# A change to a kernel

A Trainium2 kernel in raw Bass. Each change is traced through the code before it is run; then its result is given, and at the end why.

## The inputs

From the reference program:

~~~python
kernel_name = 'mk_adaln_d1_jaxref_r8_e18a4b'
~~~

The reference program's inputs, by name, type and shape:

~~~text
L0_attn_x: float32 [2, 1024, 256]
L0_attn_Wq: float32 [256, 256]
L0_attn_Wk: float32 [256, 256]
L0_attn_Wv: float32 [256, 256]
L0_attn_Wg1: float32 [256, 16]
L0_attn_Wg2: float32 [16, 256]
L0_attn_bg2: float32 [256]
L0_attn_Wgate: float32 [256, 256]
L0_attn_norm_w: float32 [16]
L0_attn_Wo: float32 [256, 256]
L0_ffn_gate_w: float32 [8, 256]
L0_ffn_expert_fc1: float32 [8, 176, 256]
L0_ffn_expert_fc2: float32 [8, 176, 256]
L0_ffn_expert_proj: float32 [8, 256, 176]
L0_ffn_shared_fc1: float32 [704, 256]
L0_ffn_shared_fc2: float32 [704, 256]
L0_ffn_shared_proj: float32 [256, 704]
L0_ffn_shared_gate_w: float32 [1, 256]
L0_c: float32 [2, 256]
L0_wmod: float32 [256, 1536]
~~~

## The kernel

This version passes the check below. Parts that the changes do not touch are left out, as marked.

~~~python
from contextlib import ExitStack
import concourse.bass as bass
from concourse import mybir
F32 = mybir.dt.float32
U32 = mybir.dt.uint32
I32 = mybir.dt.int32
ALU = mybir.AluOpType
ACT = mybir.ActivationFunctionType
AX_X = mybir.AxisListType.X
P = 128
BATCH, SEQ, HID = 2, 1024, 256
HEADS, HEAD = 16, 16
CHUNK = 64
# ... lines 14 to 16 left out
NE, TOPK, FE, FS = 8, 2, 176, 704
TOK = BATCH * SEQ
KC = HID // P
NTILE = TOK // P
BLK = 512
NBLK = TOK // BLK
BPB = SEQ // BLK
TPB = BLK // P
CPB = BLK // CHUNK
NPAIR = P // 32
FTS = (FS + P - 1) // P
ETILES = 39
ESLOTS = 40
EGRP = 8
EPAIRS = (ETILES + 1) // 2
FE0 = P
FE1 = FE - FE0
ODD0 = P + CHUNK
EPW = ODD0 + FE
XPAIRS = EGRP // 2
ESTRIDE = TOK + P
SPARE = ESLOTS - TOPK * TOK // P
# ... lines 39 to 135 left out
def free_dims(ap, dims):
    return bass.AP(ap.tensor, ap.offset, [list(ap.ap[0])] + [list(d) for d in dims])
def adaln_moe(nc, x, cT, wmod, wq, wk, wv, wg1, wg2, bg2, wgate, norm_w, wo,
              router, e_up, e_down, s_up, s_down, out):
    with ExitStack() as ctx:
# ... lines 141 to 144 left out
        def sem(name):
            return ctx.enter_context(nc.semaphore(name))
        xs_dram = nc.dram_tensor("xs_sorted", (XS_ROWS, HX), F32, kind="Internal").ap()
        mod_dram = nc.dram_tensor("mod_rows", (BATCH, 4 * HID), F32, kind="Internal").ap()
        ys_dram = nc.dram_tensor("ys_tokens", (TOPK * TOK, HID), F32, kind="Internal").ap()
        work = [ps("work0", [P, 512]), ps("work1", [P, 512])]
# ... lines 151 to 153 left out
        xn = sb("xn", [P, TPB, HID])
        xn2 = sb("xn2", [P, TPB, HID])
        h2tok = sb("h2tok", [P, NTILE, HX])
        h2T = sb("h2T", [P, 2, KC, BLK])
# ... lines 158 to 161 left out
        h2T_of = [h2T[:, 0, :, :], h2T[:, 1, :, :], za[:, :, :], hT[:, :, :]]
        ktok = xn2[:, :, :].rearrange("p t (g c) -> p t g c", g=KC)
# ... lines 164 to 166 left out
        er_pos = sb("er_pos", [P, KC, BLK])
        hs = sb("hs", [P, FTS, BLK])
        arena = sb("arena", [P, 12288])
        taken = [0]
        def part(n):
            taken[0] += n
            assert taken[0] <= 12288
            return arena[:, taken[0] - n:taken[0]]
        qeo = part(KC * BLK * 2).rearrange("p (g c h l) -> p g c h l", g=KC, c=CPB, h=2)
        kh = part(KC * BLK).rearrange("p (g n) -> p g n", g=KC)
        qf = part(KC * BLK).rearrange("p (g n) -> p g n", g=KC)
        vpad = part(TPB * KC * NPAIR * 64).rearrange("p (t r w) -> p t r w", t=TPB, r=KC * NPAIR)
        tst = part(KC * CPB * 32).rearrange("p (g c n) -> p g c n", g=KC, c=CPB)
        atm = part(2 * NPAIR * 512).rearrange("p (a j n) -> p a j n", a=2, j=NPAIR)
        vpad_odd = part(2 * KC * NPAIR * 64).rearrange("p (t r w) -> p t r w", t=2, r=KC * NPAIR)
        wmod_sb = hs[:, :, :].rearrange("p f n -> p (f n)").rearrange("p (k n) -> p k n", k=KC)
        yin = arena[:, 0:NBLK * TOPK * TPB * HID].rearrange("p (q k t c) -> p q k t c", q=NBLK, k=TOPK, t=TPB)
# ... lines 184 to 190 stand in the diff
        esil = part(2 * EPW).rearrange("p (a n) -> p a n", a=2)
        gbase = sb("gbase", [P, KC, CPB])
        f_base = sb("f_base", [P, KC, CPB])
        f_last = sb("f_last", [P, KC, CPB])
        f_all = sb("f_all", [P, KC, CPB])
        decay = sb("decay", [P, KC, 32, CPB])
        kv_in = sb("kv_in", [P, KC, 32, CPB])
        state = sb("state", [P, 2, KC, 32, CPB])
        zero_row = state[:, :, :, :, :].rearrange("p a g v c -> p (a g v c)")[:, 0:HX]
        carry = sb("carry", [P, KC, 32])
        tmask = sb("tmask", [P, KC, CPB, 32])
        sq = sb("sq", [P, 2, 512])
        yT = sb("yT", [P, KC, BLK])
        sg = sb("sg", [P, 2, KC, BLK])
        tmp = sb("tmp", [P, 2, HID])
# ... lines 206 to 214 left out
        route = er_pos[:, :, :].rearrange("p k n -> p (k n)")
        onehot = [route[:, i * BLK:i * BLK + P].rearrange("p (k t e) -> p k t e", k=TOPK, t=NTH) for i in range(2)]
# ... lines 217 to 221 left out
        tge = sg[:, 1, 0, 0:ESLOTS * NE].rearrange("p (i e) -> p i e", e=NE)
        tgap = sg[:, 1, 1, 0:ESLOTS * NE].rearrange("p (i e) -> p i e", e=NE)
# ... lines 224 to 239 left out
        causal = sb("causal", [P, 2 * NPAIR, CHUNK])
        eps_c = sb("eps_c", [P, 1])
        iota_i = sb("iota_i", [P, ESLOTS], I32)
        iota_f = sb("iota_f", [P, ESLOTS])
# ... lines 244 to 251 left out
        topf = sb("topf", [P, TOPK, NTILE])
        sgate_e = sb("sgate_e", [P, NTILE])
        sgate = sb("sgate", [P, NTILE])
        dtop = sb("dtop", [P, NTILE, TOPK])
        psum_p = sb("psum_p", [P, NTILE])
        prec = sb("prec", [P, NTILE])
        pw = sb("pw", [P, NTILE, TOPK])
# ... lines 259 to 262 left out
        ntl = sb("ntl", [P, NE])
        tend = sb("tend", [P, NE])
        ebase = sb("ebase", [P, NE])
        gap = sb("gap", [P, NE])
        row_at = sb("row_at", [P, ESLOTS])
        row_u = sb("row_u", [P, ESLOTS], U32)
        end_u = sb("end_u", [P, NE], U32)
        pos = sb("pos", [P, TOPK, NTILE])
        pos_u = sb("pos_u", [P, TOPK, NTILE], U32)
        texp = sb("texp", [P, ESLOTS])
        texp_u = sb("texp_u", [P, ESLOTS], U32)
        texp1 = sb("texp1", [P, ESLOTS])
        tok_i = sb("tok_i", [P, NTILE], I32)
        second = sb("second", [P, XPAIRS, 2])
# ... lines 277 to 284 stand in the diff
                             "ld_wo", "ld_rout", "ld_sh", "ld_ex"))
        xs_zero = sem("xs_zero")
        ones_ready = sem("ones_ready")
        const_pool, ident_ready, zero_ready, kv_full = sem("const_pool"), sem("ident_ready"), sem("zero_ready"), sem("kv_full")
        modf_ready, mod_stored, ld_rows = sem("modf_ready"), sem("mod_stored"), sem("ld_rows")
        unit_full, modr_full, nmr_ready, ld_modr = sem("unit_full"), sem("modr_full"), sem("nmr_ready"), sem("ld_modr")
        dve_step, act_step, pool_step = sem("dve_step"), sem("act_step"), sem("pool_step")
        csil_ready, csilb_ready, modc_ready, modr_ready, rows_ready = (
            sem(n) for n in ("csil_ready", "csilb_ready", "modc_ready", "modr_ready", "rows_ready"))
        ln_var, ln_rstd = [sem("ln1_var"), sem("ln2_var")], [sem("ln1_rstd"), sem("ln2_rstd")]
        xn_ready, ht_ready, tt_ready = sem("xn_ready"), sem("ht_ready"), sem("tt_ready")
        zabs_done, zmin_done, zln_done = sem("zabs_done"), sem("zmin_done"), sem("zln_done")
        r_ready, gbase_ready = sem("r_ready"), sem("gbase_ready")
        neg_ready, pos_ready, fac_ready = sem("neg_ready"), sem("pos_ready"), sem("fac_ready")
        sg_ready, v_ready, kh_ready, qeo_ready, qf_ready = (
            sem(n) for n in ("sg_ready", "v_ready", "kh_ready", "qeo_ready", "qf_ready"))
        ktok_ready, kvin_ready, state_ready, decay_ready, tst_ready = (
            sem(n) for n in ("ktok_ready", "kvin_ready", "state_ready", "decay_ready", "tst_ready"))
        at_full, atm_ready, set_used = (sem(n) for n in ("at_full", "atm_ready", "set_used"))
        ms_full = sem("ms_full")
        sq_ready, mln_done, rms_ready, m_ready, y_ready = (
            sem(n) for n in ("sq_ready", "mln_done", "rms_ready", "m_ready", "y_ready"))
        woev_done, x1_ready, h2tok_ready, h2T_ready = (
            sem(n) for n in ("woev_done", "x1_ready", "h2tok_ready", "h2T_ready"))
        logit_ready, sge_ready, sgate_ready = sem("logit_ready"), sem("sge_ready"), sem("sgate_ready")
        silu_done, hs_ready, shev_done = sem("silu_done"), sem("hs_ready"), sem("shev_done")
        picked_ready, rank_full, rank_read, dlog_ready, pexp_ready, posu_ready, texp_ready = (
            sem(n) for n in ("picked_ready", "rank_full", "rank_read", "dlog_ready", "pexp_ready", "posu_ready",
                             "texp_ready"))
        xs_ready, ld_xt, xt_full, xT_ready, up_full, esilu_done, h_ready = (
            sem("xs_ready"), [sem(f"ld_xt{i}") for i in range(XPAIRS)], sem("xt_full"), sem("xT_ready"),
            sem("up_full"), sem("esilu_done"), sem("h_ready"))
        hTp_full, hTe_ready, down_full, y_out, ys_stored = (
            sem("hTp_full"), sem("hTe_ready"), sem("down_full"), sem("y_out"), [sem(f"ys_st{i}") for i in range(4)])
        weights_ready, row_ready, end_ready = sem("weights_ready"), sem("row_ready"), sem("end_ready")
        gain_ready, sdn_scaled = sem("gain_ready"), sem("sdn_scaled")
        rt_ready = sem("rt_ready")
        goal_ready, texp1_ready, odd_ready = sem("goal_ready"), sem("texp1_ready"), sem("odd_ready")
        ld_y = [sem(f"ld_y{i}") for i in range(NBLK)]
        comb_done, out_stored = sem("comb_done"), [sem(f"out_stored{i}") for i in range(TPB)]
        def v_rows(s, t):
            return vpad_odd[:, t] if t < 2 and s % 2 else vpad[:, t]
        def released(key):
            kind, blk, j = key
            return {
                "MODC": [(modc_ready, 2)],
                "XT": [(ht_ready, 2 * blk + j + 1)],
                "LR": [(tt_ready, blk + 1)],
                "Z": [(zabs_done, 2 * blk + j + 1), (zmin_done, 2 * blk + j + 1)],
                "G": [(sg_ready, 2 * blk + j + 1)],
                "V": [(v_ready, 2 * blk + j + 1)],
# ... lines 336 to 347 left out
        def bank(key):
            return (work + at_ps[2:] + at_ps[:2])[BANK_OF[key]]
# ... lines 350 to 362 left out
        def _(sp):
# ... lines 364 to 408 left out
            sp.dma_start(edn[:, 0, :, :], e_down[:, 0:FE0, :].rearrange("e p n -> p e n")).then_inc(ld_ex, 16)
            sp.dma_start(edn[0:FE1, 1, :, :], e_down[:, FE0:FE, :].rearrange("e p n -> p e n")).then_inc(ld_ex, 16)
            sp.dma_start(edn_odd, e_down[:, FE1:FE, :].rearrange("e p n -> p e n")).then_inc(ld_ex, 16)
# ... lines 412 to 417 left out
            rreg = [sp.alloc_register(f"row{u}") for u in range(EGRP)]
            sp.load(rreg, end_u[0:1, 0:NE])
            for r in rreg:
                end = sp.snap(r, min_val=0, max_val=XS_ROWS - P)
                sp.dma_start(xs_dram[bass.ds(end, P), :], zero_row).then_inc(xs_zero, 16)
            sp.wait_ge(row_ready, 1)
            sp.wait_ge(xs_zero, 16 * (SPARE // TPB + NE))
            sp.wait_ge(xs_ready, 16 * TOPK * NTILE)
            def load_tile(u):
                row = sp.snap(rreg[u], min_val=0, max_val=XS_ROWS - P)
                sp.dma_start(xt[:, u // 2, u % 2, :], xs_dram[bass.ds(row, P), :]).then_inc(ld_xt[u // 2], 16)
            sp.load(rreg, row_u[0:1, 0:EGRP])
            for u in range(EGRP):
                load_tile(u)
            with sp.Fori(0, ESLOTS // EGRP - 1) as grp:
                sp.load(rreg, row_u[0:1, bass.ds(grp * EGRP + EGRP, EGRP)])
                for u in range(EGRP):
                    if u % 2 == 0:
                        sp.wait_ge(xt_full, grp * EGRP + u + 2)
                        sp.wait_ge(goal_ready, grp * EGRP + u + 2)
                    load_tile(u)
            for j, s in enumerate(ys_stored):
                sp.wait_ge(s, 16 * len(range(j, ETILES, 4)))
            for q in range(NBLK):
                for k in range(TOPK):
                    r0 = k * TOK + q * BLK
                    sp.dma_start(yin[:, q, k, :, :], ys_dram[r0:r0 + BLK, :].rearrange("(t p) c -> p t c", p=P)
                                 ).then_inc(ld_y[q], 16)
            for t in range(NTILE):
                sp.wait_ge(comb_done, t + 1)
                sp.dma_start(out[t * P:(t + 1) * P, :], x_sb[:, t, :]).then_inc(out_stored[t % TPB], 16)
            for s in out_stored:
                sp.wait_ge(s, 16 * (NTILE // TPB))
        @block.gpsimd
        def _(pool):
            g = nc.gpsimd
            steps = Steps(pool, pool_step)
            g.memset(ones[:, :], 1.0).then_inc(ones_ready, 1)
            g.memset(wg1_sb[:, :, :], 0.0).then_inc(zero_ready, 1)
            g.memset(wg2_sb[:, :], 0.0).then_inc(zero_ready, 1)
# ... lines 458 to 464 left out
            for m in (tri, bd16, causal):
                steps.did(g.memset(m[:, :] if m is not causal else m[:, :, :], 1.0 if m is not bd16 else 1.0 / HEAD))
# ... lines 467 to 478 left out
            for e in range(2):
                half = causal[CHUNK * e:CHUNK * (e + 1), :, :]
                steps.sync()
                steps.did(g.affine_select(out=half, in_=half, compare_op=ALU.is_ge, fill=0.0,
                                          base=0, pattern=[[0, 2 * NPAIR], [1, CHUNK]], channel_multiplier=-1))
# ... lines 484 to 489 left out
            steps.did(g.memset(resets[:, :].rearrange("p (c l) -> p c l", l=CHUNK)[:, :, 0:1], 0.0))
            steps.did(g.iota(iota_i[:, :], [[1, ESLOTS]], base=0, channel_multiplier=0))
# ... lines 492 to 494 left out
            steps.did(g.memset(h2tok[:, :, X_TURN], float(TOK)))
# ... lines 496 to 499 left out
            for j in range(NPAIR):
                q = slice(32 * j, 32 * j + 32)
# ... lines 502 to 513 left out
            for s in range(NBLK + 1):
                if s >= 1:
                    b = s - 1
                    for e in range(2):
# ... lines 518 to 520 left out
                        m = sq[:, e, :].rearrange("p (g t l) -> p g t l", g=KC, t=TPB)
                        g.tensor_tensor(m, m, tokens_of_chunks(sg[:, b % 2, :, :], e), ALU.mult).then_inc(m_ready, 1)
                if s < NBLK:
# ... lines 524 to 540 left out
                    first = 1 if s % BPB == 0 else 0
# ... lines 542 to 544 left out
                    if not first:
# ... lines 546 to 552 left out
            for hf in range(2):
# ... lines 554 to 556 left out
                for n in range(TOPK * NTH):
                    k, t = n // NTH, hf * NTH + n % NTH
                    sent = hf * TOPK * NTH + n
                    if sent and sent % TRAIN == 0:
                        pool.wait_ge(xs_ready, 16 * sent)
                    g.indirect_dma_start(out=xs_dram, out_offset=bass.IndirectOffsetOnAxis(ap=pos_u[:, k, t:t + 1], axis=0),
                                         in_=h2tok[:, t, :], in_offset=None).then_inc(xs_ready, 16)
            pool.wait_ge(texp1_ready, 1)
            def goals(q):
                slot = q % XPAIRS
                pool.wait_ge(ld_xt[slot], 32 * (q // XPAIRS + 1))
                if q >= XPAIRS:
                    pool.wait_ge(y_out, 2 * (q - XPAIRS) + 2)
                for u in range(2):
                    steps.did(g.tensor_scalar(second[:, slot, u:u + 1], xt[:, slot, u, X_EXP:X_EXP + 1],
                                              texp1[:, 2 * q + u:2 * q + u + 1], None, ALU.is_equal))
                steps.sync()
                steps.did(g.tensor_tensor(turned[:, slot, :, :], xt[:, slot, :, X_TURN:X_NONE + 1],
                                          second[:, slot, :].unsqueeze(2).broadcast_to([P, 2, 3]), ALU.mult))
                steps.sync()
                g.tensor_tensor(goal[:, slot, :, :], turned[:, slot, :, :], xt[:, slot, :, X_TOK:X_BATCH + 1],
                                ALU.add).then_inc(goal_ready, 2)
                pool.wait_ge(goal_ready, 2 * q + 2)
                steps.did(g.tensor_scalar(goal_u[:, 2 * q:2 * q + 2], goal[:, slot, :, 0], float(NOWHERE), None, ALU.add))
                steps.sync()
            def put_rows(q):
                for u in range(min(2, ETILES - 2 * q)):
# ... lines 584 to 590 stand in the diff
            for q in range(EPAIRS):
                if q + 2 < EPAIRS:
                    goals(q + 2)
                put_rows(q)
        def hidden(u):
            return esil[:, (u // 2) % 2, (u % 2) * ODD0:(u % 2) * ODD0 + FE]
        def silu_up(act, a, blk, f):
            m = SH_F[f][1]
            if blk >= 1 and f == 0:
                wait_unit(act, ("SD", blk - 1, 1))
            wait_unit(act, ("SA", blk, f))
            if f < FTS - 1:
                a.activation(hs[0:m, f, :], bank(("SA", blk, f))[0:m, :], ACT.Silu).then_inc(silu_done, 1)
                return
            for jj in range(2):
                ins = a.activation(hs[jj * m:(jj + 1) * m, f, 0:BLK // 2],
# ... lines 607 to 609 left out
        def _(act):
# ... lines 611 to 629 left out
            def fill(s, place, part=slice(None)):
# ... lines 631 to 659 left out
            def x_rows(s):
                act.wait_ge(nmr_ready, s)
                for t in range(TPB):
                    ins = a.activation(xn[:, t, :], x_sb[:, s * TPB + t, :], ACT.Identity,
# ... lines 664 to 685 left out
            def gate_exps(s):
                for gr in range(KC):
                    a.activation(er_pos[:, gr, :], gk[:, gr, :], ACT.Exp, scale=1.0 / GATE_NORM).then_inc(pos_ready, 1)
# ... lines 689 to 692 left out
                a.activation(f_last[:, :, :], gk[:, :, :].rearrange("p g (c l) -> p g c l", c=CPB)[:, :, :, CHUNK - 1],
                             ACT.Exp, scale=1.0 / GATE_NORM).then_inc(fac_ready, 1)
            def out_squares(b):
                act.wait_ge(set_used, 2 * b + 2)
                for e in range(2):
                    if b >= 1:
                        act.wait_ge(y_ready, 2 * b)
                    a.activation(sq[:, e, :], o_ps[e][:, :], ACT.Square).then_inc(sq_ready, 1)
            def out_rms(b):
                for e in range(2):
                    act.wait_ge(ms_full, 2 * b + e + 1)
                    a.activation(sq[:, e, :], at_ps[e][:, :], ACT.Ln, bias=eps_c[:, 0:1]).then_inc(mln_done, 1)
                for e in range(2):
                    act.wait_ge(mln_done, 2 * b + e + 1)
                    a.activation(sq[:, e, :], sq[:, e, :], ACT.Exp, scale=-0.5).then_inc(rms_ready, 1)
            def weight_exps(hf):
                tl = slice(hf * NTH, (hf + 1) * NTH)
# ... lines 710 to 794 left out
            sgate_exp(NBLK - 1)
            weight_exps(1)
            silu_tables()
            fill(NBLK, "top2")
            fill(NBLK, "scatter", slice(0, -EARLY_UP))
            def evac_rows(i, u):
                act.wait_ge(xt_full, i + 1)
                a.activation(xT[:, u % 2, :], at_ps[u % 2][:, 0:KC * P], ACT.Copy).then_inc(xT_ready, 1)
            def expert_silu(i, u):
                act.wait_ge(up_full, i + 1)
                a.activation(hidden(u), at_ps[2 + u % 2][:, 0:FE], ACT.Silu).then_inc(esilu_done, 1)
            evac_rows(0, 0)
            evac_rows(1, 1)
            fill(NBLK, "scatter", slice(-EARLY_UP, None))
# ... lines 809 to 836 stand in the diff
            tl = slice(hf * NTH, (hf + 1) * NTH)
            steps.did(v.tensor_copy(topf[:, :, tl], top8i[:, tl, 0:TOPK].rearrange("p t k -> p k t")))
            steps.sync()
            for k in range(TOPK):
                steps.did(v.tensor_tensor(onehot[hf][:, k, :, :], iota_f[:, 0:NE].unsqueeze(1).broadcast_to([P, NTH, NE]),
                                          topf[:, k, tl].unsqueeze(2).broadcast_to([P, NTH, NE]), ALU.is_equal))
            steps.sync()
            v.tensor_tensor(picked[hf], onehot[hf][:, 0, :, :], onehot[hf][:, 1, :, :], ALU.add).then_inc(picked_ready, 1)
            v.tensor_tensor(dlog[hf], logits[:, tl, 0:NE], top8[:, tl, 0:1].broadcast_to([P, NTH, NE]),
                            ALU.subtract).then_inc(dlog_ready, 1)
            v.tensor_tensor(dtop[:, tl, :], top8[:, tl, 0:TOPK], top8[:, tl, 0:1].broadcast_to([P, NTH, TOPK]),
                            ALU.subtract).then_inc(dlog_ready, 1)
            steps.did(v.tensor_scalar(h2tok[:, tl, X_EXP], topf[:, 1, tl], 1.0, None, ALU.add))
        def token_weights(dve, v, steps, hf):
            tl = slice(hf * NTH, (hf + 1) * NTH)
# ... lines 852 to 856 left out
            steps.did(v.tensor_tensor(pw[:, tl, :], pw[:, tl, :], prec[:, tl].unsqueeze(2).broadcast_to([P, NTH, TOPK]), ALU.mult))
# ... lines 858 to 865 left out
        def positions(dve, v, steps, hf):
            dve.wait_ge(rank_read, 2 * hf + 2)
            tl = slice(hf * NTH, (hf + 1) * NTH)
# ... lines 869 to 879 left out
            for k in range(TOPK):
# ... lines 881 to 885 left out
        def tile_tables(dve, v, steps):
# ... lines 887 to 899 left out
            steps.did(v.tensor_tensor(tge[:, :, :], iota_f[:, :].unsqueeze(2).broadcast_to([P, ESLOTS, NE]),
                                      tend[:, :].unsqueeze(1).broadcast_to([P, ESLOTS, NE]), ALU.is_ge))
            steps.sync()
            steps.did(v.tensor_tensor(tgap[:, :, :], tge[:, :, :], gap[:, :].unsqueeze(1).broadcast_to([P, ESLOTS, NE]), ALU.mult))
# ... lines 904 to 914 left out
        def _(dve):
# ... lines 916 to 925 left out
            def ln_rows(which, n, dst, tile0, last_sem):
# ... lines 927 to 930 left out
                for t in range(TPB):
                    ins = v.tensor_scalar(dst[:, t, :], x_sb[:, tile0 + t, :], rstd[:, which, t:t + 1],
                                          nmr[:, which, t:t + 1], ALU.mult, ALU.add)
                    if last_sem is not None and t == TPB - 1:
# ... lines 935 to 941 left out
            ln_rows(0, 1, xn, 0, xn_ready)
# ... lines 943 to 1009 left out
            def fill(s, place, part=slice(None)):
# ... lines 1011 to 1016 left out
            def evac_logits(b):
                tl = slice(b * TPB, (b + 1) * TPB)
# ... lines 1019 to 1028 left out
            def sgate_of(b):
                tl = slice(b * TPB, (b + 1) * TPB)
# ... lines 1031 to 1062 left out
            def h2_rows(b):
                ln_rows(1, b + 1, xn2, b * TPB, None)
# ... lines 1065 to 1067 left out
                steps.did(v.tensor_tensor(xn2[:, :, :], xn2[:, :, :], bc[0], ALU.mult))
                steps.sync()
                v.tensor_tensor(ht, xn2[:, :, :], bc[1], ALU.add).then_inc(h2tok_ready, 1)
            def gated_out(b):
                if b == 0:
                    dve.wait_ge(ld_rows, 16 * BATCH)
                for e in range(2):
# ... lines 1075 to 1077 left out
                    v.tensor_tensor(yv, ov, sq[:, e, :].rearrange("p (g t l) -> p g t l", g=KC, t=TPB),
# ... lines 1079 to 1115 left out
            for s in range(NBLK + 1):
# ... lines 1117 to 1158 left out
                fill(s, "norm", slice(0, -1))
# ... lines 1160 to 1163 left out
                if s < NBLK:
                    for gr in range(KC):
                        wait_unit(dve, ("Q", s, gr))
                        dve.wait_ge(pos_ready, 2 * s + gr + 1)
                        for h_ in range(2):
                            v.scalar_tensor_tensor(
                                out=qeo[:, gr, :, h_, :], in0=bank(("Q", s, gr))[:, :].rearrange("p (c l) -> p c l", c=CPB),
                                scalar=qsel[:, h_:h_ + 1], in1=er_pos[:, gr, :].rearrange("p (c l) -> p c l", c=CPB),
# ... lines 1172 to 1174 left out
                if b >= 0:
                    gated_out(b)
                    fill(s, "norm", slice(-1, None))
# ... lines 1178 to 1193 left out
            evac_logits(NBLK - 1)
            top_two(NBLK - 1)
            sgate_of(NBLK - 1)
            pick_experts(dve, v, steps, 1)
            token_weights(dve, v, steps, 1)
            dve.wait_ge(rank_full, 1)
            copy_ranks(dve, v, 1, at_ps[1])
            positions(dve, v, steps, 1)
            tile_tables(dve, v, steps)
            fill(NBLK, "top2")
            fill(NBLK, "scatter")
            def expert_h(i, u):
                dve.wait_ge(esilu_done, i + 1)
                v.tensor_tensor(hidden(u), at_ps[2 + u % 2][:, FE:2 * FE], hidden(u), ALU.mult).then_inc(h_ready, 1)
            def evac_hT(q, w):
# ... lines 1209 to 1256 stand in the diff
                    dve.wait_ge(ld_y[t // TPB], 16 * TOPK)
                y0, y1 = (yin[:, t // TPB, k, t % TPB:t % TPB + 2, :] for k in range(TOPK))
                steps.did(v.tensor_tensor(y0, y0, y1, ALU.add))
                steps.sync()
                xv = x_sb[:, t:t + 2, :]
                if t >= NTILE - TPB:
                    steps.did(v.tensor_tensor(xv, y0, xv, ALU.add))
                else:
                    v.tensor_tensor(xv, y0, xv, ALU.add).then_inc(comb_done, 2)
            for f in range(EARLY_UP, FTS):
                mult_up(NBLK - 1, f)
                for n in {3: (0,), 4: (1, 2, 3), 5: (4, 5, 6)}.get(f, ()):
                    combine(n)
            combine(NTILE // 2 - 1)
            steps.sync()
            for jj in range(2):
                add_scaled_down(jj)
        def shared_up(pe, t_, begin, blk, f, kinds=("SA", "SB")):
# ... lines 1275 to 1291 left out
        def shared_down(pe, t_, begin, blk, between=lambda: None):
# ... lines 1293 to 1296 left out
            for jj in range(2):
                o.append(begin(("SD", blk, jj)))
                for t in range(2):
                    tk = slice((2 * jj + t) * P, (2 * jj + t + 1) * P)
                    for f in range(FTS - 1):
                        t_.matmul(o[jj][:, t * HID:(t + 1) * HID], hs[:, f, tk], sdn_sb[:, f, :],
                                  start=(t == 0 and f == 0), stop=False, skip_group_check=True)
# ... lines 1304 to 1306 left out
                elif jj == 0:
# ... lines 1308 to 1311 left out
        def short_rows(t_, o, order):
            for t, jj in order:
                r = slice(jj * FTAIL, (jj + 1) * FTAIL)
                ins = t_.matmul(o[jj][:, t * HID:(t + 1) * HID], hs[r, FTS - 1, t * P:(t + 1) * P],
                                sdn_sb[r, FTS - 1, :], start=False, stop=True, skip_group_check=True)
# ... lines 1317 to 1319 left out
        def _(pe):
# ... lines 1321 to 1346 left out
            def mod_rows():
                pe.wait_ge(csilb_ready, 1)
                pe.wait_ge(ld_modr, 16)
                for k in range(KC):
                    for w in range(4):
                        ins = t_.matmul(o_ps[0][32 * w:32 * w + 32, 0:HID], csil_b[:, k, :, :].rearrange("p b n -> p (b n)"),
                                        wmod_sb[:, k, (w + 2) * HID:(w + 3) * HID], start=(k == 0), stop=(k == KC - 1),
                                        skip_group_check=True)
                ins.then_inc(modr_full, 1)
            def score(n, q, j):
                tl, gr = q // KC, q % KC
                r = slice(32 * j, 32 * j + 32)
                for e in range(2):
                    c = 4 * (n % 2) + 2 * tl + e
                    ins = t_.matmul(at_ps[j][CHUNK * e:CHUNK * (e + 1), q * P:(q + 1) * P],
                                    kh[r, gr, c * CHUNK:(c + 1) * CHUNK],
# ... lines 1363 to 1382 left out
            def o_reg(gr, t):
                return slice((gr * TPB + t) * CHUNK, (gr * TPB + t + 1) * CHUNK)
            def from_state(b):
                opened = [False, False]
                for t in range(TPB):
                    for gr in range(KC):
                        for e in range(2):
                            c = 2 * t + e
                            if c > 0 or b % BPB > 0:
                                for j in range(NPAIR):
                                    r = slice(32 * j, 32 * j + 32)
                                    t_.matmul(o_ps[e][r, o_reg(gr, t)], tst[r, gr, c, :],
                                              qf[r, gr, c * CHUNK:(c + 1) * CHUNK],
                                              start=not opened[e], stop=False, skip_group_check=True)
                                opened[e] = True
            def from_chunk(b, n):
                pe.wait_ge(atm_ready, NPAIR * (n + 1))
                for tl in range(2):
                    t = 2 * (n % 2) + tl
                    for gr in range(KC):
                        for h in range(2):
                            q = (tl * KC + gr) * P + h * CHUNK
                            for e in range(2):
                                ks = slice(CHUNK * e, CHUNK * (e + 1))
                                for j in range(NPAIR):
                                    ins = t_.matmul(o_ps[e][32 * j:32 * j + 32, o_reg(gr, t)],
                                                    v_rows(b, t)[ks, gr * NPAIR + j, 32 * h:32 * h + 32],
                                                    atm[ks, n % 2, j, q:q + CHUNK],
                                                    start=False, stop=(h == 1), skip_group_check=True)
                ins.then_inc(set_used, 1)
            def fill(s, place, part=slice(None)):
# ... lines 1414 to 1425 left out
            def router(b):
                pe.wait_ge(h2T_ready, 2 * b + 2)
                o = begin(("RT", b, 0))
                for k in range(KC):
                    for t in range(TPB):
                        ins = t_.matmul(o[32 * t:32 * t + 32, 0:P], rout_sb[:, k, :], h2T_of[b][:, k, t * P:(t + 1) * P],
                                        start=(k == 0), stop=(k == KC - 1), skip_group_check=True)
# ... lines 1433 to 1443 left out
            def values(s, jj):
                o = begin(("V", s, jj))
                for t in range(2):
                    tk = slice((2 * jj + t) * P, (2 * jj + t + 1) * P)
# ... lines 1448 to 1451 left out
            def transpose_x(s):
                pe.wait_ge(xn_ready, s + 1)
                for k in range(KC):
                    o = begin(("XT", s, k))
                    for t in range(TPB):
                        ins = t_.transpose(o[:, t * P:(t + 1) * P], xn[:, t, k * P:(k + 1) * P], ident[:, :])
                    ins.then_inc(unit_full, 1)
            def low_rank(s):
                pe.wait_ge(ht_ready, 2 * s + 2)
                o = begin(("LR", s, 0))
                for gr in range(KC):
                    for k in range(KC):
                        r = slice(32 * (2 * gr + k), 32 * (2 * gr + k) + 32)
                        ins = t_.matmul(o[r, :], wg1_sb[:, k, :], hT[:, k, :], start=True, stop=True)
                ins.then_inc(unit_full, 1)
            def gate_logits(s):
                pe.wait_ge(tt_ready, s + 1)
                o = [begin(("Z", s, gr)) for gr in range(KC)]
                for gr in range(KC):
                    r = slice(64 * gr, 64 * gr + 64)
                    t_.matmul(o[gr][:, :], wg2_sb[r, gr * P:(gr + 1) * P], tT[r, :], start=True, stop=True
                              ).then_inc(unit_full, 1)
            def mean_squares(b):
                for e in range(2):
                    pe.wait_ge(sq_ready, 2 * b + e + 1)
                    t_.matmul(at_ps[e][:, :], bd16[:, :], sq[:, e, :], start=True, stop=True).then_inc(ms_full, 1)
# ... lines 1478 to 1484 left out
            def project_out(b, jj):
# ... lines 1486 to 1489 left out
                for t in range(2):
                    tk = slice((2 * jj + t) * P, (2 * jj + t + 1) * P)
# ... lines 1492 to 1495 left out
            def key_values(s, e):
# ... lines 1497 to 1501 left out
                ks = slice(CHUNK * e, CHUNK * (e + 1))
                for gr in range(KC):
                    for t in range(TPB):
                        reg = slice((gr * TPB + t) * 32, (gr * TPB + t + 1) * 32)
                        for j in range(NPAIR):
                            r = slice(32 * j, 32 * j + 32)
# ... lines 1508 to 1523 left out
            for s in range(NBLK + 1):
# ... lines 1525 to 1569 left out
                elif h >= 0:
# ... lines 1571 to 1611 left out
            fill(NBLK, "scatter", slice(0, -EARLY_UP - 1))
            def rows_T(i, u):
                if u % 2 == 0:
                    pe.wait_ge(ld_xt[u // 2], 32 * (i // EGRP + 1) if isinstance(i, int) else i0_loads(i, u))
                at_least(pe, xT_ready, i, -1)
# ... lines 1617 to 1620 left out
            def i0_loads(i, u):
                return (i - u) * (32 // EGRP) + 32
            def at_least(eng, s, i, d):
                if not isinstance(i, int) or i + d > 0:
                    eng.wait_ge(s, i + d if d else i)
            def up(i, u, e):
                pe.wait_ge(xT_ready, i + 1)
                at_least(pe, h_ready, i, -1)
                for k in range(KC):
                    ins = t_.matmul(at_ps[2 + u % 2][:, 0:2 * FE], xT[:, u % 2, k * P:(k + 1) * P],
                                    eup[:, bass.ds(e, 1), k, :].rearrange("p a n -> p (a n)"), start=(k == 0), stop=(k == KC - 1))
                ins.then_inc(up_full, 1)
            def hid_T(i, q, w, tiles=2):
                pe.wait_ge(h_ready, i + tiles)
                at_least(pe, hTe_ready, q, -1)
                o, hid = o_ps[w % 2], esil[:, w % 2, :]
                for t in range(tiles):
                    f0 = t * (ODD0 + FE1)
                    t_.transpose(o[:, t * P:(t + 1) * P], hid[:, f0:f0 + P], ident[:, :])
                m = FE1 if tiles == 1 else CHUNK + FE1
                t_.transpose(o[0:m, 2 * P:3 * P], hid[:, P:P + m], ident[:, :]).then_inc(hTp_full, 1)
            def down(i, q, w, e, tiles=2):
# ... lines 1643 to 1672 stand in the diff
                        rows_T(i0 + u + 2, (u + 2) % EGRP)
                    pair_behind(lambda i, q, w, _: hid_T(i, q, w), u)
                    if u + 1 < tiles:
                        up(i0 + u + 1, u + 1, e[u + 1])
                        if not (last and u + 3 >= tiles):
                            rows_T(i0 + u + 3, (u + 3) % EGRP)
# ... lines 1679 to 1686 stand in the diff
            def previous():
                return [pe.snap(r, min_val=0, max_val=NE - 1) for r in eprev]
            pe.wait_ge(texp_ready, 1)
            fetch_experts(0)
            fill(NBLK, "scatter", slice(-EARLY_UP - 1, -EARLY_UP))
            pe.wait_ge(mln_done, 2 * NBLK)
            pe.wait_ge(rank_read, 4)
            rows_T(0, 0)
            rows_T(1, 1)
            fill(NBLK, "scatter", slice(-EARLY_UP, None))
            pe.wait_ge(ld_ex, 16 * (NE + 3))
            pe.wait_ge(shev_done, 2 * NBLK - 2)
            group(0, 0)
            with pe.Fori(1, ESLOTS // EGRP - 1) as grp:
                group(grp * EGRP, grp * XPAIRS, before=previous())
# ... lines 1702 to 1708 stand in the diff
                shared_up(pe, t_, begin, NBLK - 1, f)
            shared_down(pe, t_, begin, NBLK - 1)
def kernel(**inputs):
    import numpy as np
    import concourse.bacc as bacc
    from concourse.bass_utils import run_bass_kernel_spmd
    v = {n: np.asarray(a) for n, a in inputs.items()}
    arrays = {
        "x": v["L0_attn_x"].reshape(TOK, HID),
        "cT": v["L0_c"].reshape(BATCH, KC, P).transpose(2, 1, 0),
        "wmod": np.concatenate([v["L0_wmod"][:, i * HID:(i + 1) * HID] for i in (0, 1, 2, 3, 4, 5)], axis=1),
        "wq": v["L0_attn_Wq"], "wk": v["L0_attn_Wk"], "wv": v["L0_attn_Wv"],
        "wg1": v["L0_attn_Wg1"], "wg2": v["L0_attn_Wg2"], "bg2": v["L0_attn_bg2"],
        "wgate": v["L0_attn_Wgate"], "norm_w": v["L0_attn_norm_w"], "wo": v["L0_attn_Wo"],
        "router": np.concatenate([v["L0_ffn_gate_w"], v["L0_ffn_shared_gate_w"]], axis=0).T,
# ... lines 1724 to 1734 left out
    out = nc.dram_tensor("out_rows", (TOK, HID), F32, kind="ExternalOutput").ap()
    adaln_moe(nc, out=out, **args)
    r = run_bass_kernel_spmd(nc, [data], core_ids=[0])
    return r.results[0]["out_rows"].reshape(BATCH, SEQ, HID)
~~~

## The check

Each version is built for the chip and then run in the instruction-level simulator with its race detector on. The run must end, and the outputs must be finite and agree with the reference within bounds. A version can fail by a data race, a semaphore race, a deadlock, NaN or inf, wrong values, a read of memory that it has not written, or a refusal by the build. The simulator fills memory that was never written with NaN and refuses most reads of bytes that still belong to an earlier tile.

## Change 1, to the kernel above

~~~diff
--- before.py
+++ after.py
@@ -184,7 +184,7 @@
         taken[0] = 0
         eup = part(NE * KC * 2 * FE).rearrange("p (e k n) -> p e k n", e=NE, k=KC)
         edn = part(2 * NE * HID).rearrange("p (k e n) -> p k e n", e=NE, k=2)
-        tail_odd = xn2[:, 0:2, :]
+        tail_odd = xn2[:, :, :]
         xt = h2tok[:, 0:EGRP, :].rearrange("p (a t) c -> p a t c", t=2)
         xT = part(2 * KC * P).rearrange("p (a n) -> p a n", a=2)
         hTe = part(2 * 3 * P).rearrange("p (a n) -> p a n", a=2)
@@ -277,8 +277,8 @@
         turned = sb("turned", [P, XPAIRS, 2, 3])
         goal = sb("goal", [P, XPAIRS, 2, 3])
         goal_u = sb("goal_u", [P, ESLOTS], U32)
-        row_step, row_gain = sq[:, 0, 0:HID], sq[:, 1, :].rearrange("p (a n) -> p a n", a=2)
-        yout = er_pos[:, :, :].rearrange("p a (t c) -> p a t c", t=2)
+        row_step, row_gain = sq[:, 0, 0:HID], xn
+        yout = [home[:, a, :].rearrange("p (t c) -> p t c", t=2) for home in (er_pos, h2T[:, 0, :, :]) for a in range(2)]
         ld_x = [sem(f"ld_x{i}") for i in range(NBLK)]
         ld_c, ld_mod, ld_wg, ld_wgate, ld_wv, ld_wk, ld_wq, ld_wo, ld_rout, ld_sh, ld_ex = (
             sem(n) for n in ("ld_c", "ld_mod", "ld_wg", "ld_wgate", "ld_wv", "ld_wk", "ld_wq",
@@ -584,7 +584,7 @@
                     i = 2 * q + u
                     pool.wait_ge(y_out, i + 1)
                     g.indirect_dma_start(out=ys_dram, out_offset=bass.IndirectOffsetOnAxis(ap=goal_u[:, i:i + 1], axis=0),
-                                         in_=yout[:, q % 2, u, :], in_offset=None, bounds_check=TOPK * TOK - 1,
+                                         in_=yout[q % 4][:, u, :], in_offset=None, bounds_check=TOPK * TOK - 1,
                                          oob_is_err=False).then_inc(ys_stored[i % 4], 16)
             goals(0)
             goals(1)
@@ -809,28 +809,28 @@
             act.wait_ge(texp_ready, 1)
             act.wait_ge(ld_ex, 16 * (NE + 3))
             ereg = [act.alloc_register(f"odd_expert{u}") for u in range(EGRP)]
-            def odd_rows(q, w, e):
-                act.wait_ge(down_full, q - 1)
+            def odd_rows(d, w, e):
+                act.wait_ge(down_full, d)
                 copy_odd_rows(w, e)
             def copy_odd_rows(w, e):
-                a.activation(tail_odd[CHUNK:CHUNK + FE1, w % 2, :], edn[0:FE1, 0, bass.ds(e, 1), :].rearrange("p a n -> p (a n)"),
+                a.activation(tail_odd[CHUNK:CHUNK + FE1, w, :], edn[0:FE1, 0, bass.ds(e, 1), :].rearrange("p a n -> p (a n)"),
                              ACT.Copy).then_inc(odd_ready, 1)
-            def group(i0, q0, tiles=EGRP, first=False, last=False):
+            def group(i0, d0, tiles=EGRP, first=False, last=False):
                 act.load(ereg, texp_u[0:1, bass.ds(i0, EGRP)])
                 e = [act.snap(r, min_val=0, max_val=NE - 1) for r in ereg]
                 for u in range(tiles):
                     expert_silu(i0 + u, u)
                     if u % 2:
-                        if first and u < 4:
+                        if first:
                             copy_odd_rows(u // 2, e[u])
                         else:
-                            odd_rows(q0 + u // 2, u // 2, e[u])
+                            odd_rows(d0 + u // 4 - 1, u // 2, e[u])
                     if not (last and u + 2 >= tiles):
                         evac_rows(i0 + u + 2, u)
             group(0, 0, first=True)
             with act.Fori(1, ESLOTS // EGRP - 1) as grp:
-                group(grp * EGRP, grp * XPAIRS)
-            group(ESLOTS - EGRP, ESLOTS // 2 - XPAIRS, tiles=ETILES - ESLOTS + EGRP, last=True)
+                group(grp * EGRP, grp * (XPAIRS // 2))
+            group(ESLOTS - EGRP, (ESLOTS // 2 - XPAIRS) // 2, tiles=ETILES - ESLOTS + EGRP, last=True)
             for f in range(EARLY_UP, FTS):
                 silu_up(act, a, NBLK - 1, f)
         def pick_experts(dve, v, steps, hf):
@@ -1209,48 +1209,50 @@
                 dve.wait_ge(hTp_full, q + 1)
                 v.tensor_copy(hTe[:, w % 2, :], o_ps[w % 2][:, 0:3 * P]).then_inc(hTe_ready, 1)
             def row_gains(i, u):
-                if not isinstance(i, int) or i:
+                if u % 4 == 0 and (not isinstance(i, int) or i):
                     dve.wait_ge(y_out, i)
                 dve.wait_ge(goal_ready, i + 2)
                 for t in range(2):
-                    v.scalar_tensor_tensor(out=row_gain[:, t, :], in0=row_step, scalar=goal[:, (u // 2) % XPAIRS, t, 2:3],
+                    v.scalar_tensor_tensor(out=row_gain[:, u % 4 + t, :], in0=row_step, scalar=goal[:, (u // 2) % XPAIRS, t, 2:3],
                                            in1=rows[:, 0, GB, :], op0=ALU.mult, op1=ALU.add).then_inc(gain_ready, 1)
-            def evac_y(i0, q0, u):
-                dve.wait_ge(down_full, q0 + u // 2 + 1)
+            def evac_y(i0, d0, u):
+                dve.wait_ge(down_full, d0 + u // 4 + 1)
                 dve.wait_ge(gain_ready, i0 + u + 2 - u % 2)
-                v.scalar_tensor_tensor(out=yout[:, (u // 2) % 2, u % 2, :], in0=work[u % 2][:, 0:HID],
-                                       scalar=goal[:, (u // 2) % XPAIRS, u % 2, 1:2], in1=row_gain[:, u % 2, :],
+                c = slice((u // 2) % 2 * HID, (u // 2) % 2 * HID + HID)
+                v.scalar_tensor_tensor(out=yout[(u // 2) % 4][:, u % 2, :], in0=work[u % 2][:, c],
+                                       scalar=goal[:, (u // 2) % XPAIRS, u % 2, 1:2], in1=row_gain[:, u % 4, :],
                                        op0=ALU.mult, op1=ALU.mult).then_inc(y_out, 1)
             def y_slot_free(i0, u):
-                n = 16 * (u // 4)
-                if not isinstance(i0, int) or i0 or n:
+                n = 16 * (u // 4) - 16
+                if not isinstance(i0, int) or i0:
                     dve.wait_ge(ys_stored[u % 4], i0 * 4 + n)
-            def group(i0, q0, tiles=EGRP, first=False):
+            def out_rows(i0, d0, u, tiles=4):
+                for n in range(u, u + tiles):
+                    y_slot_free(i0, n)
+                    evac_y(i0, d0, n)
+            def group(i0, q0, d0, tiles=EGRP, first=False):
                 for u in range(0, tiles, 2):
                     expert_h(i0 + u, u)
                     if u or not first:
                         evac_hT(q0 + u // 2 - 1, (u // 2 - 1) % XPAIRS)
-                        row_gains(i0 + u - 2 if u else i0 - 2, (u - 2) % EGRP)
                     if u + 1 < tiles:
                         expert_h(i0 + u + 1, u + 1)
-                    for t in range(2):
-                        if u:
-                            y_slot_free(i0, u - 2 + t)
-                            evac_y(i0, q0, u - 2 + t)
-                        elif not first:
-                            y_slot_free(i0 - EGRP, EGRP - 2 + t)
-                            evac_y(i0 - EGRP, q0 - XPAIRS, EGRP - 2 + t)
+                    if u == 4:
+                        out_rows(i0, d0, 0)
+                    elif u == 0 and not first:
+                        out_rows(i0 - EGRP, d0 - XPAIRS // 2, 4)
+                    elif u % 4 == 2:
+                        row_gains(i0 + u - 2, u - 2)
+                        row_gains(i0 + u, u)
             dve.wait_ge(y_ready, 2 * NBLK)
             steps.did(v.tensor_tensor(row_step, rows[:, 1, GB, :], rows[:, 0, GB, :], ALU.subtract))
             steps.sync()
-            group(0, 0, first=True)
+            group(0, 0, 0, first=True)
             with dve.Fori(1, ESLOTS // EGRP - 1) as grp:
-                group(grp * EGRP, grp * XPAIRS)
-            group(ESLOTS - EGRP, ESLOTS // 2 - XPAIRS, tiles=ETILES - ESLOTS + EGRP)
+                group(grp * EGRP, grp * XPAIRS, grp * (XPAIRS // 2))
+            group(ESLOTS - EGRP, ESLOTS // 2 - XPAIRS, (ESLOTS // 2 - XPAIRS) // 2, tiles=ETILES - ESLOTS + EGRP)
             evac_hT(EPAIRS - 1, XPAIRS - 1)
-            row_gains(ETILES - 1, EGRP - 2)
-            y_slot_free(ESLOTS - EGRP, EGRP - 2)
-            evac_y(ESLOTS - EGRP, ESLOTS // 2 - XPAIRS, EGRP - 2)
+            out_rows(ESLOTS - EGRP, (ESLOTS // 2 - XPAIRS) // 2, 4, tiles=3)
             def combine(n):
                 t = 2 * n
                 if n % 2 == 0:
@@ -1643,30 +1645,45 @@
                 pe.wait_ge(hTe_ready, q + 1)
                 if isinstance(i, int) and i == 0:
                     pe.wait_ge(hs_ready, FTS * (NBLK - 1) + EARLY_UP)
-                at_least(pe, y_out, i, 0)
+                if w % 2 == 0:
+                    at_least(pe, y_out, i, 0)
+                c = slice(w % 2 * HID, w % 2 * HID + HID)
                 for t in range(tiles):
                     main = edn_odd if t else edn[:, 0, :, :]
-                    t_.matmul(work[t][:, 0:HID], hTe[:, w % 2, t * P:(t + 1) * P],
-                              main[:, bass.ds(e[t], 1), :].rearrange("p a n -> p (a n)"), start=True, stop=False)
-                ins = t_.matmul(work[0][:, 0:HID], hTe[0:FE1, w % 2, 2 * P:3 * P],
-                                edn[0:FE1, 1, bass.ds(e[0], 1), :].rearrange("p a n -> p (a n)"), start=False, stop=True)
-                if tiles == 2:
+                    t_.matmul(work[t][:, c], hTe[:, w % 2, t * P:(t + 1) * P],
+                              main[:, bass.ds(e[t], 1), :].rearrange("p a n -> p (a n)"),
+                              start=(w % 2 == 0), stop=False, skip_group_check=True)
+            def down_short(q, w, e, tiles=4):
+                if tiles == 4:
                     pe.wait_ge(odd_ready, q + 1)
-                    r = slice(CHUNK, CHUNK + FE1)
-                    ins = t_.matmul(work[1][:, 0:HID], hTe[r, w % 2, 2 * P:3 * P], tail_odd[r, w % 2, :],
-                                    start=False, stop=True)
+                else:
+                    pe.wait_ge(odd_ready, q)
+                r = slice(CHUNK, CHUNK + FE1)
+                for a in range(2):
+                    c = slice(a * HID, a * HID + HID)
+                    ins = t_.matmul(work[0][:, c], hTe[0:FE1, a, 2 * P:3 * P],
+                                    edn[0:FE1, 1, bass.ds(e[2 * a], 1), :].rearrange("p a n -> p (a n)"),
+                                    start=False, stop=True, skip_group_check=True)
+                    if 2 * a + 1 < tiles:
+                        ins = t_.matmul(work[1][:, c], hTe[r, a, 2 * P:3 * P], tail_odd[r, (w - 1 + a) % XPAIRS, :],
+                                        start=False, stop=True, skip_group_check=True)
                 ins.then_inc(down_full, 1)
             ereg = [pe.alloc_register(f"expert{u}") for u in range(EGRP)]
             def fetch_experts(i0):
                 pe.load(ereg, texp_u[0:1, bass.ds(i0, EGRP)])
-            eprev = [pe.alloc_register(f"expert_prev{u}") for u in range(2)]
+            eprev = [pe.alloc_register(f"expert_prev{u}") for u in range(4)]
             def group(i0, q0, before=None, tiles=EGRP, last=False):
                 e = [pe.snap(r, min_val=0, max_val=NE - 1) for r in ereg]
                 def pair_behind(step, u):
                     if u:
                         step(i0 + u - 2, q0 + u // 2 - 1, u // 2 - 1, e[u - 2:u])
                     elif before is not None:
-                        step(i0 - 2, q0 - 1, XPAIRS - 1, before)
+                        step(i0 - 2, q0 - 1, XPAIRS - 1, before[2:4])
+                def short_behind(u):
+                    if u == 4:
+                        down_short(q0 + 1, 1, e[0:4])
+                    elif u == 0 and before is not None:
+                        down_short(q0 - 1, XPAIRS - 1, before)
                 for u in range(0, tiles, 2):
                     up(i0 + u, u, e[u])
                     if not (last and u + 2 >= tiles):
@@ -1679,8 +1696,9 @@
                     if last and u + 2 >= tiles:
                         shared_up(pe, t_, begin, NBLK - 1, EARLY_UP, kinds=("SA",))
                     pair_behind(down, u)
+                    short_behind(u)
                     if u == 0:
-                        for r, v_ in zip(eprev, e[-2:]):
+                        for r, v_ in zip(eprev, e[-4:]):
                             pe.reg_mov(r, v_)
                         if not last:
                             fetch_experts(i0 + EGRP)
@@ -1702,7 +1720,8 @@
             group(ESLOTS - EGRP, ESLOTS // 2 - XPAIRS, before=previous(), tiles=ETILES - ESLOTS + EGRP, last=True)
             hid_T(ETILES - 1, EPAIRS - 1, XPAIRS - 1, tiles=1)
             shared_up(pe, t_, begin, NBLK - 1, EARLY_UP, kinds=("SB",))
-            down(ETILES - 1, EPAIRS - 1, XPAIRS - 1, previous()[0:1], tiles=1)
+            down(ETILES - 1, EPAIRS - 1, XPAIRS - 1, previous()[2:3], tiles=1)
+            down_short(EPAIRS - 1, XPAIRS - 1, previous(), tiles=3)
             shared_up(pe, t_, begin, NBLK - 1, EARLY_UP + 1)
             pe.wait_ge(y_out, ETILES)
             for f in range(EARLY_UP + 2, FTS):
~~~

### Trace

1. Hunks in order.
   - `tail_odd` grows from 2 to 4 slots of `xn2`.
   - `row_gain` moves from `sq[:, 1]` to `xn` (4 slots). `yout` goes from 2 pair slots in `er_pos` to 4, over `er_pos` and `h2T[:, 0]`.
   - Pool's scatter reads `yout[q % 4]`.
   - ACT: `odd_rows` waits on a `down_full` count that now steps once per two pairs.
   - DVE: `row_gains`, `evac_y`, `y_slot_free` and a new `out_rows`. Evacuation comes in fours and the `ys_stored` threshold drops by 16.
   - PE: `down` uses column halves of `work[t]`. The new `down_short` does the short rows for two pairs. `eprev` has 4 registers.
   - The tail calls use `previous()[2:3]` and `tiles=3`.

2. PSUM halves and written bits. An even pair writes columns 0:256 of `work[t]` with `start=True`, clearing the whole bank's bits. The odd pair writes 256:512 with `start=False` onto clear bits, so it overwrites. `down_short` then adds to both halves. Pair 19 has w=3, writes only `work[0]` columns 256:512, and its short rows skip `work[1]` for a=1 (3 < 3 is false). The sums are whole.

3. Can PE reopen a bank while DVE reads it? An even `down` does `at_least(pe, y_out, i, 0)`. At i=8 it needs all of tiles 0..7 evacuated; at i=12 it needs 12. The odd `down` follows an even one with no DVE read between, since `evac_y` waits for the `down_full` that only `down_short` raises. Closed by that wait.

4. `hTe` reuse. `down_short` reads slots 0 and 1. Slot 0 is rewritten by `evac_hT` after `hTp_full`, raised by a `hid_T` issued after `down_short` (u=6, or u=2 of the next group). Matmuls complete in program order, so the slot is safe.

5. Experts. At u=4, `e[0:4]` supplies `e[0]` and `e[2]`. At u=0, `before` holds the former group's e[4..7], and `before[2:4]` serves its last pair. `reg_mov` comes after `short_behind(u)`. At the end `previous()` holds the last group's e[4..7], so `[2:3]` is tile 38. Correct.

6. `down_full` and `tail_odd`. There are two shorts per group, ten in all. Slot w in group g was last read by short number 2(g-1)+w//2, so the needed count is 2g+w//2-1. The code waits `d0 + u // 4 - 1` with d0=2g: equal. The last group has d0=8, and u=5 waits 8, reached by PE at u=0 of that group. `odd_ready` for q=1 is 2; for q=19 the `tiles=3` branch waits 19, and ACT makes 16+3=19 copies. The slots read, `(w - 1 + a) % XPAIRS`, are 0,1 or 2,3. These match.

7. DVE gains. At u=2 of group g, `row_gains` waits `y_out` 8g, and at u=6 it waits 8g+4. Both were raised by the preceding `out_rows`, so all four slots of `xn` are free. `gain_ready` reaches 40 at the end, and tile 38 wants 32+6+2=40. `evac_y` in the tail wants `down_full` 8+1+1=10, which equals the ten shorts.

8. Does Pool block DVE? DVE at u=2 of group g needs goals(4g+1), issued after `put_rows(4g-2)`, which needs `y_out` 8g-2; that is past after u=0. At u=6 it needs goals(4g+3), after `put_rows(4g)`, needing 8g+2; u=4 gave 8g+4. SP loading tile 18 needs `goal_ready` 12, i.e. goals(5), after `y_out` 6, raised in group 1 at u=0. PE asks for tile 18 in group 2. No cycle.

9. New homes. `xn`, `xn2` slots 2:4 and `h2T[:, 0]` served earlier phases. In the printed lines their last users, `transpose_x`, `h2_rows` and the block-0 `h2T_of[0]` readers, precede through the `y_ready`, `h2tok_ready` and `shev_done` chains. Block 3 uses `hT`. Left-out lines might hold other aliases.

10. `yout` reuse. Tile i writes pair slot (i//2)%4, last used by tile i-8. The code waits `ys_stored[u % 4]` for `i0 * 4 + n`, n=16*(u//4)-16. For i=8: `ys_stored[0] >= 32-16 = 16`. As a count of whole transfers that names tile 0's scatter. But which increments can make the 16?

11. `ys_stored[i % 4]` is raised by tiles 0, 4, 8, ... . Pool issues tile 4's scatter once `pool.wait_ge(y_out, i + 1)` sees 5. DVE raises `y_out` to 5..8 in group 1 at u=0, before it reaches u=4 and the wait for tile 8. Pool has no `ys_stored` wait between tiles 0 and 4; `goals(q + 2)` waits only on `ld_xt`, `y_out` and its own steps. So tile 0's and tile 4's scatters may both be in flight on `ys_stored[0]`.

12. Does queue order close this? The Trainium skill's DMA page states that two DMAs in flight on one semaphore can satisfy a wait for the first one's count with the second's early engine increments, and that same-queue DMAs are not ordered in completion. Value 16 can therefore be, for example, 15 increments from tile 0 and one from tile 4.

13. Was that so before? The old threshold was 16*(i//4), every scatter issued on that semaphore. Tile 4 waited for tile 0, so tile 4's `y_out`, and hence its scatter, came after tile 0's completion. One transfer was in flight per semaphore. Dropping 16 from n removes exactly that. The same holds at tile 12 (`ys_stored[0] >= 32`, with tiles 4 and 8 open) and in the last group. SP's final waits take full totals and are sound.

14. The consequence is that `evac_y` for tile 8 may overwrite `yout[0][:, 0]` while tile 0's scatter still reads it. The first thing wrong is the wait itself, which increments of different transfers can meet. Space, operands, bits and counts hold elsewhere and no deadlock was found. The forecast is a semaphore race on `ys_stored`; a data race on `yout` is the nearest alternative report.

Verdict before the run: it fails with a semaphore race (chance of passing: 10 in 100).

### Result

The version failed with a semaphore race.

~~~text
SemaphoreRace: DVE (I-2573) waits for semaphore $201 ys_st0 >= 16, which can be met by Pool (I-653) (incremented it to 16) and also by Pool (I-690) (incremented it to 32): on hardware the wait may pass after either.
~~~

## Trying a fix

Steps 11 to 13 found this fault: `ys_st0 >= 16` is DVE's wait (I-2573), and two Pool scatters, I-653 and I-690, can meet it. A repair must give each of the eight `yout` slots its own semaphore; `ys_stored[1]` to `[3]` slip alike.

~~~diff
--- before.py
+++ after.py
@@ -316,5 +316,5 @@
             sem("up_full"), sem("esilu_done"), sem("h_ready"))
         hTp_full, hTe_ready, down_full, y_out, ys_stored = (
-            sem("hTp_full"), sem("hTe_ready"), sem("down_full"), sem("y_out"), [sem(f"ys_st{i}") for i in range(4)])
+            sem("hTp_full"), sem("hTe_ready"), sem("down_full"), sem("y_out"), [sem(f"ys_st{i}") for i in range(EGRP)])
         weights_ready, row_ready, end_ready = sem("weights_ready"), sem("row_ready"), sem("end_ready")
         gain_ready, sdn_scaled = sem("gain_ready"), sem("sdn_scaled")
@@ -438,5 +438,5 @@
                     load_tile(u)
             for j, s in enumerate(ys_stored):
-                sp.wait_ge(s, 16 * len(range(j, ETILES, 4)))
+                sp.wait_ge(s, 16 * len(range(j, ETILES, EGRP)))
             for q in range(NBLK):
                 for k in range(TOPK):
@@ -586,5 +586,5 @@
                     g.indirect_dma_start(out=ys_dram, out_offset=bass.IndirectOffsetOnAxis(ap=goal_u[:, i:i + 1], axis=0),
                                          in_=yout[q % 4][:, u, :], in_offset=None, bounds_check=TOPK * TOK - 1,
-                                         oob_is_err=False).then_inc(ys_stored[i % 4], 16)
+                                         oob_is_err=False).then_inc(ys_stored[i % EGRP], 16)
             goals(0)
             goals(1)
@@ -1224,7 +1224,6 @@
                                        op0=ALU.mult, op1=ALU.mult).then_inc(y_out, 1)
             def y_slot_free(i0, u):
-                n = 16 * (u // 4) - 16
                 if not isinstance(i0, int) or i0:
-                    dve.wait_ge(ys_stored[u % 4], i0 * 4 + n)
+                    dve.wait_ge(ys_stored[u], i0 * (16 // EGRP))
             def out_rows(i0, d0, u, tiles=4):
                 for n in range(u, u + tiles):
~~~

Tile i waits for 16 * (i // 8) on its own slot's semaphore. Tile i's scatter follows `y_out` i + 1, hence that wait, so each semaphore has one transfer in flight. SP's totals become 80 for slots 0 to 6 and 64 for slot 7. Four more semaphores are needed; `$201` suggests room below 256. The slot distance stays eight tiles, so no new deadlock is expected. A data race in a new home, hidden so far, is the main remaining risk. Chance of passing: 87 in 100.

The patched version passed the check.

The run confirms the cure: tile 8's wait can now be met only by tile 0's scatter, and likewise on the other seven semaphores. Eight semaphores are not the only repair, though the try says that a repair must use them. Putting `n` back to `16 * (u // 4)` would also leave one transfer in flight per semaphore, but each tile would again wait for the scatter four tiles before it, which gives up the deeper `yout`; that was not run. It adds no order beyond the slot's own reuse and keeps every part of the change, at the price of four semaphores. The four hunks passed together, so none is proven alone, and the patched version was not run on a chip. No further place to mend shows in the printed lines.

## Why change 1 failed

The Trainium skill's DMA page gives the rule: with two DMAs in flight on one semaphore, early engine increments of the second can fill the count meant for the first. Before the change, `n = 16 * (u // 4)` made the wait cover every scatter issued so far on that semaphore. On a chip (not run) the failing version might overwrite `yout[0]` while tile 0's scatter still reads it.

The trace in hindsight. Steps 10 to 13 decided it and hold. Step 9 rested partly on left-out lines about earlier users of `xn`, `xn2` and `h2T`; the patched version keeps those homes and passed, so the simulator found nothing there. The data race on `yout` that step 14 names as nearest alternative comes from the same lost order, and the patch removes it.

To carry over. When a change deepens a buffer and lowers a DMA semaphore's wait to match, count how many transfers on that semaphore can be open at the wait. If a later one, not counted by the wait, is ordered neither after the wait nor after the increments that the wait counts, the count does not identify the earlier one. Then give the transfers that can be open together separate semaphores, or keep a wait that counts all of them.
